# A change to a kernel

A Trainium2 kernel in Tile for eight cores. Each change is traced through the code before it is run; then its result is given, and at the end why.

## The reference

~~~python
import numpy as np
import jax
import jax.numpy as jnp
def _softmax(x, axis=-1):
    return jax.nn.softmax(x, axis=axis)
def _gelu(x):
    return jax.nn.gelu(x, approximate=True)
def _silu(x):
    return jax.nn.silu(x)
def _sigmoid(x):
    return jax.nn.sigmoid(x)
def _layernorm(x, axis=-1, eps=1e-5):
    m = jnp.mean(x, axis=axis, keepdims=True)
    v = jnp.var(x, axis=axis, keepdims=True)
    return (x - m) / jnp.sqrt(v + eps)
def _scatter_add(tgt, idx, src, axis=0):
    return tgt.at[idx].add(src)
def _segment_sum(src, seg, n):
    return jax.ops.segment_sum(src, seg, n)
kernel_name = 'mk_conv_seq_d1_conv_nchw256_4e88a3'
def setup_float32(seed: int = 0):
    np.random.seed(seed)
    _w = jnp.asarray
    def _rec_inputs():
        import jax
        import jax.numpy as jnp
        _gk = jax.random.key(0)
        x = -8.015e-05 + 0.9999 * jax.random.normal(jax.random.fold_in(_gk, 1), (32, 256, 80, 80), jnp.float32)
        return x
    x = _rec_inputs()
    def _L0_conv_setup():
        import jax, jax.numpy as jnp
        import numpy as np
        E = 4
        K = 2
        BN_EPS = 0.001
        def _silu(y):
            return y * jax.nn.sigmoid(y)
        def _bn_silu_nchw(y, g, b, m, v):
            scale = (g / jnp.sqrt(v + BN_EPS))[None, :, None, None]
            shift = (b - m * g / jnp.sqrt(v + BN_EPS))[None, :, None, None]
            return _silu(y * scale + shift)
        key = jax.random.key(0)
        ks = jax.random.split(key, 20)
        B, C1, C2, H, W = (32, 256, 256, 80, 80)
        c_ = C2 // 2
        s = 0.05
        return {'x': jax.random.normal(ks[0], (B, C1, H, W), jnp.float32), 'w1': jax.random.normal(ks[1], (c_, C1), jnp.float32) * s, 'bn1_g': jax.random.uniform(ks[2], (c_,), jnp.float32, 0.5, 1.5), 'bn1_b': jax.random.normal(ks[3], (c_,), jnp.float32) * s, 'bn1_m': jax.random.normal(ks[4], (c_,), jnp.float32) * s, 'bn1_v': jax.random.uniform(ks[5], (c_,), jnp.float32, 0.5, 1.5), 'router_w': jax.random.normal(ks[6], (E, c_), jnp.float32) * s, 'router_b': jax.random.normal(ks[7], (E,), jnp.float32) * s, 'ew': jax.random.normal(ks[8], (E, c_, c_, 3, 3), jnp.float32) * s, 'ebn_g': jax.random.uniform(ks[9], (E, c_), jnp.float32, 0.5, 1.5), 'ebn_b': jax.random.normal(ks[10], (E, c_), jnp.float32) * s, 'ebn_m': jax.random.normal(ks[11], (E, c_), jnp.float32) * s, 'ebn_v': jax.random.uniform(ks[12], (E, c_), jnp.float32, 0.5, 1.5), 'w3': jax.random.normal(ks[13], (C2, c_), jnp.float32) * s, 'bn3_g': jax.random.uniform(ks[14], (C2,), jnp.float32, 0.5, 1.5), 'bn3_b': jax.random.normal(ks[15], (C2,), jnp.float32) * s, 'bn3_m': jax.random.normal(ks[16], (C2,), jnp.float32) * s, 'bn3_v': jax.random.uniform(ks[17], (C2,), jnp.float32, 0.5, 1.5)}
    _L0_conv_all = _L0_conv_setup()
    _L0_conv_in = {k: v for k, v in _L0_conv_all.items() if k in ('w1', 'bn1_g', 'bn1_b', 'bn1_m', 'bn1_v', 'router_w', 'router_b', 'ew', 'ebn_g', 'ebn_b', 'ebn_m', 'ebn_v', 'w3', 'bn3_g', 'bn3_b', 'bn3_m', 'bn3_v', )}
    del _L0_conv_all
    return {
        "x": x,
        "L0_conv_w1": _L0_conv_in["w1"],
        "L0_conv_bn1_g": _L0_conv_in["bn1_g"],
        "L0_conv_bn1_b": _L0_conv_in["bn1_b"],
        "L0_conv_bn1_m": _L0_conv_in["bn1_m"],
        "L0_conv_bn1_v": _L0_conv_in["bn1_v"],
        "L0_conv_router_w": _L0_conv_in["router_w"],
        "L0_conv_router_b": _L0_conv_in["router_b"],
        "L0_conv_ew": _L0_conv_in["ew"],
        "L0_conv_ebn_g": _L0_conv_in["ebn_g"],
        "L0_conv_ebn_b": _L0_conv_in["ebn_b"],
        "L0_conv_ebn_m": _L0_conv_in["ebn_m"],
        "L0_conv_ebn_v": _L0_conv_in["ebn_v"],
        "L0_conv_w3": _L0_conv_in["w3"],
        "L0_conv_bn3_g": _L0_conv_in["bn3_g"],
        "L0_conv_bn3_b": _L0_conv_in["bn3_b"],
        "L0_conv_bn3_m": _L0_conv_in["bn3_m"],
        "L0_conv_bn3_v": _L0_conv_in["bn3_v"],
    }
def reference_float32(x, L0_conv_w1, L0_conv_bn1_g, L0_conv_bn1_b, L0_conv_bn1_m, L0_conv_bn1_v, L0_conv_router_w, L0_conv_router_b, L0_conv_ew, L0_conv_ebn_g, L0_conv_ebn_b, L0_conv_ebn_m, L0_conv_ebn_v, L0_conv_w3, L0_conv_bn3_g, L0_conv_bn3_b, L0_conv_bn3_m, L0_conv_bn3_v):
    import jax
    import jax.numpy as jnp
    def _L0_conv_ref(x, w1, bn1_g, bn1_b, bn1_m, bn1_v, router_w, router_b, ew, ebn_g, ebn_b, ebn_m, ebn_v, w3, bn3_g, bn3_b, bn3_m, bn3_v):
        import jax, jax.numpy as jnp
        import numpy as np
        E = 4
        K = 2
        BN_EPS = 0.001
        def _silu(y):
            return y * jax.nn.sigmoid(y)
        def _bn_silu_nchw(y, g, b, m, v):
            scale = (g / jnp.sqrt(v + BN_EPS))[None, :, None, None]
            shift = (b - m * g / jnp.sqrt(v + BN_EPS))[None, :, None, None]
            return _silu(y * scale + shift)
        B, C1, H, W = x.shape
        c_ = w1.shape[0]
        x_in = _bn_silu_nchw(jnp.einsum('bchw,oc->bohw', x, w1), bn1_g, bn1_b, bn1_m, bn1_v)
        tokens = x_in.transpose(0, 2, 3, 1).reshape(-1, c_)
        N = tokens.shape[0]
        logits = tokens @ router_w.T + router_b
        probs = jax.nn.softmax(logits, axis=-1)
        topw, topi = jax.lax.top_k(probs, K)
        topw = topw / jnp.sum(topw, axis=-1, keepdims=True)
        wd = jnp.zeros((N, E), tokens.dtype).at[jnp.arange(N)[:, None], topi].set(topw)
        center = ew[:, :, :, 1, 1]
        ye = jnp.einsum('nc,eoc->neo', tokens, center)
        inv = ebn_g / jnp.sqrt(ebn_v + BN_EPS)
        ye = _silu(ye * inv[None] + (ebn_b - ebn_m * inv)[None])
        out_moe = jnp.einsum('neo,ne->no', ye, wd)
        out_moe = out_moe.reshape(B, H, W, c_).transpose(0, 3, 1, 2)
        x_out = _bn_silu_nchw(jnp.einsum('bchw,oc->bohw', out_moe, w3), bn3_g, bn3_b, bn3_m, bn3_v)
        return x_out + x
    def _gn(v, G=32, eps=1e-5):
        B_, C_, H_, W_ = v.shape
        g = v.reshape(B_, G, C_ // G, H_, W_)
        m = jnp.mean(g, axis=(2, 3, 4), keepdims=True)
        s = jnp.var(g, axis=(2, 3, 4), keepdims=True)
        return ((g - m) / jnp.sqrt(s + eps)).reshape(v.shape)
    def _ln_c(v, eps=1e-6):
        m = jnp.mean(v, axis=1, keepdims=True)
        s = jnp.var(v, axis=1, keepdims=True)
        return (v - m) / jnp.sqrt(s + eps)
    def _ln_t(v, eps=1e-5):
        m = jnp.mean(v, axis=-1, keepdims=True)
        s = jnp.var(v, axis=-1, keepdims=True)
        return (v - m) / jnp.sqrt(s + eps)
    def _to_tokens(v):
        B_, C_, H_, W_ = v.shape
        return v.reshape(B_, C_, H_ * W_).transpose(0, 2, 1)
    def _from_tokens(t, like):
        B_, C_, H_, W_ = like.shape
        return t.transpose(0, 2, 1).reshape(B_, C_, H_, W_)
    x = _L0_conv_ref(x, L0_conv_w1, L0_conv_bn1_g, L0_conv_bn1_b, L0_conv_bn1_m, L0_conv_bn1_v, L0_conv_router_w, L0_conv_router_b, L0_conv_ew, L0_conv_ebn_g, L0_conv_ebn_b, L0_conv_ebn_m, L0_conv_ebn_v, L0_conv_w3, L0_conv_bn3_g, L0_conv_bn3_b, L0_conv_bn3_m, L0_conv_bn3_v)
    return x
_drawn_inputs = setup_float32
def setup_float32(seed=0):
    import zlib
    import numpy as np
    out = dict(_drawn_inputs(seed))
    spreads = {}
    factors = {'L0_conv_bn1_g': 3.337,
     'L0_conv_bn1_b': 8.0,
     'L0_conv_bn1_m': 8.0,
     'L0_conv_bn1_v': 4.463,
     'L0_conv_router_b': 6.003,
     'L0_conv_ebn_g': 4.929,
     'L0_conv_ebn_b': 8.0,
     'L0_conv_ebn_m': 7.935,
     'L0_conv_ebn_v': 8.0,
     'L0_conv_bn3_g': 4.229,
     'L0_conv_bn3_v': 7.827}
    for name, (base, spread) in spreads.items():
        noise = np.random.default_rng([zlib.crc32(name.encode()), seed]).standard_normal(out[name].shape)
        drawn = base * np.exp(spread * noise) if base else spread * noise
        out[name] = jnp.asarray(drawn.astype(out[name].dtype))
    for name, factor in factors.items():
        out[name] = (out[name] * factor).astype(out[name].dtype)
    return out
def setup_inputs():
    return {k: jnp.asarray(v).astype(jnp.bfloat16) for k, v in setup_float32(0).items()}
def reference(**inputs):
    out = reference_float32(**{k: v.astype(jnp.float32) for k, v in inputs.items()})
    return jax.tree.map(lambda v: v.astype(jnp.bfloat16), out)
~~~

## The kernel

This version passes the check below.

~~~python
from concourse import bass, mybir
from concourse.libnrt import PhysicalAddress, get_dma_mask_from_physical, logical_to_physical_core_id
from concourse.masks import make_identity
BF = mybir.dt.bfloat16
F32 = mybir.dt.float32
ALU = mybir.AluOpType
ACTF = mybir.ActivationFunctionType
AX = mybir.AxisListType
NB = 4
T = 800
H2 = 400
TT = 100
NT = T // TT
ROUNDS = 32
E = 4
EPS = 0.001
P0 = "L0_conv_"
def input_shard_spec():
    return {"x": (None, None, ("core_a", "core_b", "hbm"), None)}
def _pa(logical):
    return PhysicalAddress.from_phys(logical_to_physical_core_id(logical, 0))
def kernel(tc, ins, outs):
    nc = tc.nc
    out = outs[0]
    POOL = mybir.EngineType.Pool
    pid = nc.partition_id()
    is0 = pid == 0
    oo = out[:].rearrange("b (h c) y x -> b c h (y x)", h=2)
    xx = ins["x"][:].rearrange("b (h c) y x -> b c h (y x)", h=2)
    with (
        tc.sbuf_pool(name="const", bufs=1) as cp,
        tc.sbuf_pool(name="slots", bufs=1) as sp,
        tc.sbuf_pool(name="xin", bufs=4) as xp,
        tc.sbuf_pool(name="work", bufs=2) as wp,
        tc.sbuf_pool(name="fin", bufs=3) as fp,
        tc.sbuf_pool(name="route", bufs=2) as rp,
        tc.psum_pool(name="mm", bufs=3) as pp,
        tc.psum_pool(name="lg", bufs=2) as lp,
    ):
        ident = cp.tile([128, 128], BF, name="ident")
        make_identity(nc, ident[:])
        w1r = cp.tile([128, 256], BF, name="w1r")
        nc.sync.dma_start(out=w1r[:], in_=ins[P0 + "w1"][:])
        vec = cp.tile([28, 128], BF, name="vec")
        for i, n in enumerate(("bn1_g", "bn1_b", "bn1_m", "bn1_v")):
            nc.scalar.dma_start(out=vec[i:i + 1, :], in_=ins[P0 + n][:].unsqueeze(0))
        for i, n in enumerate(("ebn_g", "ebn_b", "ebn_m", "ebn_v")):
            nc.scalar.dma_start(out=vec[4 + 4 * i:8 + 4 * i, :], in_=ins[P0 + n][:])
        for i, n in enumerate(("bn3_g", "bn3_b", "bn3_m", "bn3_v")):
            nc.sync.dma_start(out=vec[20 + 2 * i:22 + 2 * i, :], in_=ins[P0 + n][:].rearrange("(h c) -> h c", h=2))
        rwr = cp.tile([4, 128], BF, name="rwr")
        nc.sync.dma_start(out=rwr[:], in_=ins[P0 + "router_w"][:])
        rbb = cp.tile([128, E], BF, name="rbb")
        nc.sync.dma_start(out=rbb[:], in_=ins[P0 + "router_b"][:].unsqueeze(0).to_broadcast([128, E]))
        ewr = cp.tile([128, E, 1152], BF, name="ewr")
        nc.scalar.dma_start(out=ewr[:], in_=ins[P0 + "ew"][:].rearrange("e o c a b -> o e (c a b)"))
        w3r = cp.tile([128, 2, 128], BF, name="w3r")
        nc.sync.dma_start(out=w3r[:], in_=ins[P0 + "w3"][:].rearrange("(h o) c -> o h c", h=2))
        def tr(dst, src, n, m):
            ps = lp.tile([128, 128], BF, name="tps", tag="lg")
            nc.tensor.transpose(ps[:m, :n], src, ident[:n, :n])
            nc.vector.tensor_copy(dst, ps[:m, :n])
        w1T = cp.tile([128, 2, 128], BF, name="w1T")
        for k in range(2):
            tr(w1T[:, k, :], w1r[:, k * 128:(k + 1) * 128], 128, 128)
        vt = cp.tile([128, 28], F32, name="vt")
        tr(vt[:], vec[:], 28, 128)
        rwT = cp.tile([128, E], BF, name="rwT")
        tr(rwT[:], rwr[:], 4, 128)
        ewc = cp.tile([128, E, 128], BF, name="ewc")
        nc.vector.tensor_copy(ewc[:], ewr[:].rearrange("o e (c k) -> o e c k", k=9)[:, :, :, 4])
        ewT = cp.tile([128, E, 128], BF, name="ewT")
        for e in range(E):
            tr(ewT[:, e, :], ewc[:, e, :], 128, 128)
        w3T = cp.tile([128, 2, 128], BF, name="w3T")
        for h in range(2):
            tr(w3T[:, h, :], w3r[:, h, :], 128, 128)
        sc = cp.tile([128, 7], F32, name="sc")
        sh = cp.tile([128, 7], F32, name="sh")
        var = cp.tile([128, 7], F32, name="var")
        for o, n, base in ((0, 1, 0), (1, 4, 4), (5, 2, 20)):
            nc.vector.tensor_scalar(out=var[:, o:o + n], in0=vt[:, base + 3 * n:base + 4 * n], scalar1=EPS, scalar2=None, op0=ALU.add)
        nc.scalar.activation(out=var[:], in_=var[:], func=ACTF.Sqrt)
        nc.vector.reciprocal(out=var[:], in_=var[:])
        for o, n, base in ((0, 1, 0), (1, 4, 4), (5, 2, 20)):
            s = slice(o, o + n)
            nc.vector.tensor_tensor(out=sc[:, s], in0=var[:, s], in1=vt[:, base:base + n], op=ALU.mult)
            nc.vector.tensor_tensor(out=sh[:, s], in0=sc[:, s], in1=vt[:, base + 2 * n:base + 3 * n], op=ALU.mult)
            nc.vector.tensor_tensor(out=sh[:, s], in0=vt[:, base + n:base + 2 * n], in1=sh[:, s], op=ALU.subtract)
        nc.vector.tensor_scalar(out=sc[:, 5:7], in0=sc[:, 5:7], scalar1=0.5, scalar2=None, op0=ALU.mult)
        rbt = cp.tile([128, NT, E], F32, name="rbt")
        for t in range(NT):
            nc.gpsimd.tensor_copy(rbt[:, t, :], rbb[:])
        tri = cp.tile([128, NT, E, E], F32, name="tri")
        nc.gpsimd.memset(tri[:], 0.0)
        for e in range(1, E):
            nc.gpsimd.memset(tri[:, :, e, 0:e], 1.0)
        slots = [sp.tile([128, 8, 2 * T], BF, name=f"slot{i}") for i in range(NB)]
        xts, xis, wds, yes, prs, fins = {}, {}, {}, {}, {}, {}
        def load(b):
            xts[b] = xt = xp.tile([128, 2, T], BF, name="xt")
            nc.sync.dma_start(out=xt[:], in_=xx[b])
        def conv(b):
            xt = xts[b]
            ps = pp.tile([128, 2, 512], F32, name="ps", tag="mm")
            for k in range(2):
                for j in range(2):
                    nc.tensor.matmul(ps[:, j, :H2], lhsT=w1T[:, k, :], rhs=xt[:, k, j * H2:(j + 1) * H2], start=(k == 0), stop=(k == 1))
            xis[b] = xi = wp.tile([128, T], BF, name="xi")
            nc.scalar.activation(out=xi[:].rearrange("p (j t) -> p j t", j=2), in_=ps[:, :, :H2], func=ACTF.Silu, scale=sc[:, 0:1], bias=sh[:, 0:1])
        def route(b):
            xi = xis[b]
            pl = lp.tile([128, NT, E], F32, name="pl", tag="lg")
            for t in range(NT):
                nc.tensor.matmul(pl[:TT, t, :], lhsT=xi[:, t * TT:(t + 1) * TT], rhs=rwT[:], start=True, stop=True)
            L = rp.tile([128, NT, E], F32, name="L")
            nc.vector.tensor_tensor(out=L[:TT], in0=pl[:TT], in1=rbt[:TT], op=ALU.add)
            lj = L[:TT].unsqueeze(2).to_broadcast([TT, NT, E, E])
            le = L[:TT].unsqueeze(3).to_broadcast([TT, NT, E, E])
            gt = rp.tile([128, NT, E, E], F32, name="gt")
            eq = rp.tile([128, NT, E, E], F32, name="eq")
            nc.vector.tensor_tensor(out=eq[:TT], in0=lj, in1=le, op=ALU.is_equal)
            nc.vector.tensor_tensor(out=gt[:TT], in0=lj, in1=le, op=ALU.is_gt)
            nc.vector.tensor_tensor(out=eq[:TT], in0=eq[:TT], in1=tri[:TT], op=ALU.mult)
            nc.vector.tensor_tensor(out=gt[:TT], in0=gt[:TT], in1=eq[:TT], op=ALU.add)
            rank = rp.tile([128, NT, E], F32, name="rank")
            nc.vector.tensor_reduce(out=rank[:TT], in_=gt[:TT], axis=AX.X, op=ALU.add)
            mask = rp.tile([128, NT, E], F32, name="mask")
            nc.vector.tensor_scalar(out=mask[:TT], in0=rank[:TT], scalar1=1.5, scalar2=None, op0=ALU.is_lt)
            ml = rp.tile([128, NT, E], F32, name="ml")
            nc.vector.tensor_tensor(out=ml[:TT], in0=mask[:TT], in1=L[:TT], op=ALU.mult)
            s2 = rp.tile([128, NT], F32, name="s2")
            nc.vector.tensor_reduce(out=s2[:TT], in_=ml[:TT], axis=AX.X, op=ALU.add)
            d = rp.tile([128, NT, E], F32, name="d")
            nc.vector.scalar_tensor_tensor(out=d[:TT], in0=s2[:TT].unsqueeze(2).to_broadcast([TT, NT, E]), scalar=-0.5, in1=L[:TT], op0=ALU.mult, op1=ALU.add)
            nc.scalar.activation(out=d[:TT], in_=d[:TT], func=ACTF.Tanh)
            wds[b] = wd = rp.tile([128, NT, E], BF, name="wd")
            nc.vector.scalar_tensor_tensor(out=wd[:TT], in0=d[:TT], scalar=1.0, in1=mask[:TT], op0=ALU.add, op1=ALU.mult)
        def expert(b, e):
            xi = xis[b]
            pe_ = pp.tile([128, 2, 512], F32, name="pe_", tag="mm")
            for j in range(2):
                nc.tensor.matmul(pe_[:, j, :H2], lhsT=ewT[:, e, :], rhs=xi[:, j * H2:(j + 1) * H2], start=True, stop=True)
            yes[b, e] = ye = wp.tile([128, T], BF, name="ye")
            nc.scalar.activation(out=ye[:].rearrange("p (j t) -> p j t", j=2), in_=pe_[:, :, :H2], func=ACTF.Silu, scale=sc[:, 1 + e:2 + e], bias=sh[:, 1 + e:2 + e])
        def weigh(b, e):
            if e == 0:
                prs[b] = wp.tile([128, E, T], BF, name="pr")
            wd, ye, pr = wds[b], yes[b, e], prs[b]
            pb = pp.tile([128, 2, 512], F32, name="pb", tag="mm")
            for t in range(NT):
                j, q = divmod(t, NT // 2)
                nc.tensor.matmul(pb[:, j, q * TT:(q + 1) * TT], lhsT=wd[:TT, t, e:e + 1].to_broadcast([TT, 128]), rhs=ident[:TT, :TT], start=True, stop=True)
            nc.vector.tensor_tensor(out=pr[:, e, :].rearrange("p (j t) -> p j t", j=2), in0=pb[:, :, :H2], in1=ye[:].rearrange("p (j t) -> p j t", j=2), op=ALU.mult)
        def last(b, h):
            if h == 0:
                fins[b] = fp.tile([128, 2, T], BF, name="fin")
            pr, fin, xt = prs[b], fins[b], xts[b]
            po = pp.tile([128, 2, 512], F32, name="po", tag="mm")
            for e in range(E):
                for j in range(2):
                    nc.tensor.matmul(po[:, j, :H2], lhsT=w3T[:, h, :], rhs=pr[:, e, j * H2:(j + 1) * H2], start=(e == 0), stop=(e == E - 1))
            so = wp.tile([128, T], BF, name="so")
            nc.scalar.activation(out=so[:].rearrange("p (j t) -> p j t", j=2), in_=po[:, :, :H2], func=ACTF.Silu, scale=sc[:, 5 + h:6 + h], bias=sh[:, 5 + h:6 + h])
            nc.vector.tensor_tensor(out=fin[:, h, :], in0=so[:], in1=xt[:, h, :], op=ALU.add)
        def compute(b):
            nxt = b + 1 < ROUNDS
            if b == 0:
                load(0)
                load(1)
                conv(0)
                route(0)
                expert(0, 0)
            if b + 2 < ROUNDS:
                load(b + 2)
            weigh(b, 0)
            expert(b, 1)
            if nxt:
                conv(b + 1)
            weigh(b, 1)
            expert(b, 2)
            if nxt:
                route(b + 1)
            weigh(b, 2)
            expert(b, 3)
            weigh(b, 3)
            if nxt:
                expert(b + 1, 0)
            last(b, 0)
            last(b, 1)
            return fins[b]
        with tc.collective(replica_groups=[list(range(8))], shared_outs=[s[:] for s in slots], sems=2 * NB) as cc:
            recv, ack = cc.sems[:NB], cc.sems[NB:]
            for b in range(ROUNDS):
                fin = compute(b)
                s = b % NB
                slot = slots[s]
                for arm in tc.SwitchCoreId([POOL], n=128):
                    r = arm.logical % 8
                    base = arm.logical - r
                    me = int(arm)
                    if r == 0:
                        if b == 0:
                            cc.wait_entry_barrier(synchronizes=[k[:] for k in slots])
                        total = 0
                        peers = []
                        free = 0xFFFF
                        for q in (4, 5, 6, 7, 1, 2, 3):
                            to = _pa(base + q)
                            mask = get_dma_mask_from_physical(me, to.phys)
                            total += bin(get_dma_mask_from_physical(to.phys, me)).count("1")
                            bit = 1 << ((mask & free).bit_length() - 1)
                            free &= ~bit
                            peers.append((to, bit))
                        if b >= NB:
                            to, bit = peers[0]
                            cc.remote_sem_update(ack[s], pid=to.pnc, routing_id=to.rid, dma_engine_mask=bit, release=[slot[:]])
                            cc.remote_dma_fused([
                                bass.RemoteDMATransfer(dma_engine_mask=bit, srcs=[], dsts=[bass.Dst(None, rid=to.rid, pnc=to.pnc, write_sem=ack[s].sem)])
                                for to, bit in peers[1:]
                            ])
                        cc.wait_inc(recv[s], total, acquire=[slot[:]])
                    else:
                        to = _pa(base)
                        mask = get_dma_mask_from_physical(me, to.phys)
                        if b >= NB:
                            cc.wait_inc(ack[s], 1, block_collective=True)
                        cc.remote_dma(slot[:, r], fin[:].rearrange("p h t -> p (h t)"), remote_sem=recv[s], pid=to.pnc, routing_id=to.rid, dma_engine_mask=mask)
                dst = oo[b].rearrange("c h (r t) -> c r h t", r=8)
                nc.sync.dma_start(out=dst[:, 0], in_=fin[:], cond=is0)
                for r in range(1, 8):
                    nc.sync.dma_start(out=dst[:, r], in_=slot[:, r].rearrange("c (h t) -> c h t", h=2), cond=is0)
~~~

## The check

Each version is built for the chip and then run in the instruction-level simulator with its race detector on. The run must end, and the outputs must be finite and agree with the reference within bounds. A version can fail by a data race, a semaphore race, a deadlock, NaN or inf, wrong values, a read of memory that it has not written, or a refusal by the build. The simulator fills memory that was never written with NaN and refuses most reads of bytes that still belong to an earlier tile. Tile gives a tile its slot at its first write; tiles of one tag take their slots in the order in which the code first writes them, while other ready work may be reordered; a deadlock over slots is found when the kernel is built.

## Change 1, to the kernel above

~~~diff
--- before.py
+++ after.py
@@ -11,12 +11,13 @@
 H2 = 400
 TT = 100
 NT = T // TT
+NX = 6
 ROUNDS = 32
 E = 4
 EPS = 0.001
 P0 = "L0_conv_"
 def input_shard_spec():
-    return {"x": (None, None, ("core_a", "core_b", "hbm"), None)}
+    return {}
 def _pa(logical):
     return PhysicalAddress.from_phys(logical_to_physical_core_id(logical, 0))
 def kernel(tc, ins, outs):
@@ -25,12 +26,13 @@
     POOL = mybir.EngineType.Pool
     pid = nc.partition_id()
     is0 = pid == 0
+    not0 = pid != 0
     oo = out[:].rearrange("b (h c) y x -> b c h (y x)", h=2)
     xx = ins["x"][:].rearrange("b (h c) y x -> b c h (y x)", h=2)
     with (
         tc.sbuf_pool(name="const", bufs=1) as cp,
         tc.sbuf_pool(name="slots", bufs=1) as sp,
-        tc.sbuf_pool(name="xin", bufs=4) as xp,
+        tc.sbuf_pool(name="xin", bufs=2) as xp,
         tc.sbuf_pool(name="work", bufs=2) as wp,
         tc.sbuf_pool(name="fin", bufs=3) as fp,
         tc.sbuf_pool(name="route", bufs=2) as rp,
@@ -95,18 +97,39 @@
         nc.gpsimd.memset(tri[:], 0.0)
         for e in range(1, E):
             nc.gpsimd.memset(tri[:, :, e, 0:e], 1.0)
+        xring = [sp.tile([128, 2, T], BF, name=f"xr{i}") for i in range(NX)]
         slots = [sp.tile([128, 8, 2 * T], BF, name=f"slot{i}") for i in range(NB)]
         xts, xis, wds, yes, prs, fins = {}, {}, {}, {}, {}, {}
         def load(b):
-            xts[b] = xt = xp.tile([128, 2, T], BF, name="xt")
-            nc.sync.dma_start(out=xt[:], in_=xx[b])
+            xts[b] = xt = xring[b % NX]
+            src = xx[b][:, :, bass.ds(pid * T, T)]
+            if b < NX:
+                nc.sync.dma_start(out=xt[:], in_=src)
+                return
+            nc.sync.dma_start(out=xt[:], in_=src, cond=not0)
+            xg = xp.tile([128, 2, T], BF, name="xg")
+            helper = 1 + b % 7
+            nc.sync.dma_start(out=xg[:], in_=xx[b][:, :, 0:T], cond=(pid == helper))
+            for arm in tc.SwitchCoreId([POOL], n=128):
+                r = arm.logical % 8
+                base = arm.logical - r
+                if r == 0:
+                    to = _pa(base + helper)
+                    bit = 1 << (get_dma_mask_from_physical(int(arm), to.phys).bit_length() - 1)
+                    n = bin(get_dma_mask_from_physical(to.phys, int(arm))).count("1")
+                    cc.remote_sem_update(xack, pid=to.pnc, routing_id=to.rid, dma_engine_mask=bit, release=[xt[:]])
+                    cc.wait_inc(xrecv[b % NX], n, acquire=[xt[:]])
+                elif r == helper:
+                    to = _pa(base)
+                    cc.wait_inc(xack, 1, block_collective=True)
+                    cc.remote_dma(xt[:].rearrange("p h t -> p (h t)"), xg[:].rearrange("p h t -> p (h t)"), remote_sem=xrecv[b % NX], pid=to.pnc, routing_id=to.rid, dma_engine_mask=get_dma_mask_from_physical(int(arm), to.phys))
         def conv(b):
             xt = xts[b]
             ps = pp.tile([128, 2, 512], F32, name="ps", tag="mm")
             for k in range(2):
                 for j in range(2):
                     nc.tensor.matmul(ps[:, j, :H2], lhsT=w1T[:, k, :], rhs=xt[:, k, j * H2:(j + 1) * H2], start=(k == 0), stop=(k == 1))
-            xis[b] = xi = wp.tile([128, T], BF, name="xi")
+            xis[b] = xi = fp.tile([128, T], BF, name="xi")
             nc.scalar.activation(out=xi[:].rearrange("p (j t) -> p j t", j=2), in_=ps[:, :, :H2], func=ACTF.Silu, scale=sc[:, 0:1], bias=sh[:, 0:1])
         def route(b):
             xi = xis[b]
@@ -163,70 +186,74 @@
             so = wp.tile([128, T], BF, name="so")
             nc.scalar.activation(out=so[:].rearrange("p (j t) -> p j t", j=2), in_=po[:, :, :H2], func=ACTF.Silu, scale=sc[:, 5 + h:6 + h], bias=sh[:, 5 + h:6 + h])
             nc.vector.tensor_tensor(out=fin[:, h, :], in0=so[:], in1=xt[:, h, :], op=ALU.add)
-        def compute(b):
-            nxt = b + 1 < ROUNDS
-            if b == 0:
-                load(0)
-                load(1)
-                conv(0)
-                route(0)
-                expert(0, 0)
-            if b + 2 < ROUNDS:
-                load(b + 2)
-            weigh(b, 0)
-            expert(b, 1)
-            if nxt:
-                conv(b + 1)
-            weigh(b, 1)
-            expert(b, 2)
-            if nxt:
-                route(b + 1)
-            weigh(b, 2)
-            expert(b, 3)
-            weigh(b, 3)
-            if nxt:
-                expert(b + 1, 0)
-            last(b, 0)
-            last(b, 1)
-            return fins[b]
-        with tc.collective(replica_groups=[list(range(8))], shared_outs=[s[:] for s in slots], sems=2 * NB) as cc:
-            recv, ack = cc.sems[:NB], cc.sems[NB:]
+        def send(b):
+            s = b % NB
+            slot, fin = slots[s], fins[b]
+            for arm in tc.SwitchCoreId([POOL], n=128):
+                r = arm.logical % 8
+                base = arm.logical - r
+                me = int(arm)
+                if r == 0:
+                    total = 0
+                    peers = []
+                    free = 0xFFFF
+                    for q in (4, 5, 6, 7, 1, 2, 3):
+                        to = _pa(base + q)
+                        mask = get_dma_mask_from_physical(me, to.phys)
+                        total += bin(get_dma_mask_from_physical(to.phys, me)).count("1")
+                        bit = 1 << ((mask & free).bit_length() - 1)
+                        free &= ~bit
+                        peers.append((to, bit))
+                    if b >= NB:
+                        to, bit = peers[0]
+                        cc.remote_sem_update(ack[s], pid=to.pnc, routing_id=to.rid, dma_engine_mask=bit, release=[slot[:]])
+                        cc.remote_dma_fused([
+                            bass.RemoteDMATransfer(dma_engine_mask=bit, srcs=[], dsts=[bass.Dst(None, rid=to.rid, pnc=to.pnc, write_sem=ack[s].sem)])
+                            for to, bit in peers[1:]
+                        ])
+                    cc.wait_inc(recv[s], total, acquire=[slot[:]])
+                else:
+                    to = _pa(base)
+                    mask = get_dma_mask_from_physical(me, to.phys)
+                    if b >= NB:
+                        cc.wait_inc(ack[s], 1, block_collective=True)
+                    cc.remote_dma(slot[:, r], fin[:].rearrange("p h t -> p (h t)"), remote_sem=recv[s], pid=to.pnc, routing_id=to.rid, dma_engine_mask=mask)
+            dst = oo[b].rearrange("c h (r t) -> c r h t", r=8)
+            nc.sync.dma_start(out=dst[:, 0], in_=fin[:], cond=is0)
+            for r in range(1, 8):
+                nc.sync.dma_start(out=dst[:, r], in_=slot[:, r].rearrange("c (h t) -> c h t", h=2), cond=is0)
+        with tc.collective(replica_groups=[list(range(8))], shared_outs=[s[:] for s in slots] + [x[:] for x in xring], sems=2 * NB + NX + 1) as cc:
+            recv, ack, xrecv, xack = cc.sems[:NB], cc.sems[NB:2 * NB], cc.sems[2 * NB:2 * NB + NX], cc.sems[2 * NB + NX]
+            for arm in tc.SwitchCoreId([POOL], n=128):
+                if arm.logical % 8 == 0:
+                    cc.wait_entry_barrier(synchronizes=[k[:] for k in slots])
+            for b in range(3):
+                load(b)
+            conv(0)
+            route(0)
+            expert(0, 0)
+            conv(1)
             for b in range(ROUNDS):
-                fin = compute(b)
-                s = b % NB
-                slot = slots[s]
-                for arm in tc.SwitchCoreId([POOL], n=128):
-                    r = arm.logical % 8
-                    base = arm.logical - r
-                    me = int(arm)
-                    if r == 0:
-                        if b == 0:
-                            cc.wait_entry_barrier(synchronizes=[k[:] for k in slots])
-                        total = 0
-                        peers = []
-                        free = 0xFFFF
-                        for q in (4, 5, 6, 7, 1, 2, 3):
-                            to = _pa(base + q)
-                            mask = get_dma_mask_from_physical(me, to.phys)
-                            total += bin(get_dma_mask_from_physical(to.phys, me)).count("1")
-                            bit = 1 << ((mask & free).bit_length() - 1)
-                            free &= ~bit
-                            peers.append((to, bit))
-                        if b >= NB:
-                            to, bit = peers[0]
-                            cc.remote_sem_update(ack[s], pid=to.pnc, routing_id=to.rid, dma_engine_mask=bit, release=[slot[:]])
-                            cc.remote_dma_fused([
-                                bass.RemoteDMATransfer(dma_engine_mask=bit, srcs=[], dsts=[bass.Dst(None, rid=to.rid, pnc=to.pnc, write_sem=ack[s].sem)])
-                                for to, bit in peers[1:]
-                            ])
-                        cc.wait_inc(recv[s], total, acquire=[slot[:]])
-                    else:
-                        to = _pa(base)
-                        mask = get_dma_mask_from_physical(me, to.phys)
-                        if b >= NB:
-                            cc.wait_inc(ack[s], 1, block_collective=True)
-                        cc.remote_dma(slot[:, r], fin[:].rearrange("p h t -> p (h t)"), remote_sem=recv[s], pid=to.pnc, routing_id=to.rid, dma_engine_mask=mask)
-                dst = oo[b].rearrange("c h (r t) -> c r h t", r=8)
-                nc.sync.dma_start(out=dst[:, 0], in_=fin[:], cond=is0)
-                for r in range(1, 8):
-                    nc.sync.dma_start(out=dst[:, r], in_=slot[:, r].rearrange("c (h t) -> c h t", h=2), cond=is0)
+                if b + 3 < ROUNDS:
+                    load(b + 3)
+                if b + 1 < ROUNDS:
+                    route(b + 1)
+                weigh(b, 0)
+                expert(b, 1)
+                if b:
+                    last(b - 1, 0)
+                weigh(b, 1)
+                expert(b, 2)
+                if b:
+                    last(b - 1, 1)
+                    send(b - 1)
+                weigh(b, 2)
+                expert(b, 3)
+                if b + 2 < ROUNDS:
+                    conv(b + 2)
+                weigh(b, 3)
+                if b + 1 < ROUNDS:
+                    expert(b + 1, 0)
+            last(ROUNDS - 1, 0)
+            last(ROUNDS - 1, 1)
+            send(ROUNDS - 1)
~~~

### Trace

1. Hunks in order.
 - `NX = 6`, and `input_shard_spec` returns `{}`, so `x` arrives whole, 6400 columns instead of 800.
 - `not0` is added; pool `xin` goes from 4 bufs to 2.
 - `xring` adds six `[128, 2, T]` tiles in `sp`.
 - `load` fills the ring. From b = 6 on, core 0 gets its block from a helper core through `xg`, `xack` and `xrecv`.
 - `xi` moves from `wp` (2) to `fp` (3).
 - `compute` is removed. The arms become `send(b)`, the entry barrier is hoisted, `shared_outs` gains the ring, and there are 15 semaphores.
 - The new loop runs `last(b-1)` and `send(b-1)` inside round b, with `conv` two rounds ahead and `route` one.

2. Does each core read the right columns? `oo` and `xx` view (y x) as 6400, and `dst` splits that into r blocks of 800. The slice `bass.ds(pid * T, T)` gives core 0 columns 0..799 and core 7 columns 5600..6399, in bounds. Block r of the output comes from core r's `fin`, and its x from block pid. This needs pid to equal `arm.logical % 8`. The passing code equates `pid == 0` with r == 0; the printed lines do not define the other values. With eight cores numbered 0..7 the two agree. The helper reads `xx[b][:, :, 0:T]`, which is core 0's block.

3. Who writes `xt` before `conv(b)` reads it? For b = 0..5 every core's sync DMA does. For b = 6, cores 1..7 write under `cond=not0`. Core 0 skips that write and reaches `cc.wait_inc(xrecv[0], n, acquire=[xt[:]])`. `n` counts the bits of the mask from helper to core 0, and the helper passes that same mask to `remote_dma`, so the counts match. The `acquire` makes `conv` and `last` on core 0 follow the arrival. Every byte is covered: `xt` and `xg` are both 2 × 800 bf16.

4. Is `xg` ever read unwritten? It is written only where pid == helper and read only in `elif r == helper`. At b = 6 the helper is 1 + 6 = 7; at b = 7 it is 1; at b = 12 it is 6; at b = 13 it is 7 again; at b = 31 it is 4. Elsewhere the skipped write has no reader. Two slots suffice, because each `remote_dma` reads its `xg` before the tile two loads later takes the slot.

5. Can the helper overwrite a ring tile core 0 still reads? `load(B)` reuses the tile of B-6. Its readers are `conv(B-6)` and both halves of `last(B-6)`. `load(6)` is issued at b = 3; `last(0, ...)` was issued at b = 1. For the last load, 31 at b = 28, `last(25)` was issued at b = 26. The update carries `release=[xt[:]]`, so it follows those reads, and the helper waits `xack` before sending. Each helper's own refill of `xt` is ordered by ordinary tile dependencies on its own core.

6. Can two increments meet one wait on the single `xack`? It is one semaphore per core, and core 0 updates only the helper's copy. Helper 7 gets updates for b = 6, 13, 20 and 27. Core 0 issues the b = 13 update after it has waited `xrecv[0]` for b = 6. That increment came from helper 7's DMA, issued after helper 7's own wait. So the first wait is complete before the second increment. The one-bit mask makes one increment against `wait_inc(xack, 1, ...)`.

7. The same for `xrecv[b % 6]`: index 0 serves b = 6 (helper 7) and b = 12 (helper 6). Helper 6 sends only after an update core 0 issues later than its wait for b = 6. Thus the different senders are chained through core 0. `recv` and `ack` keep their masks and counts: `ack[s]` starts at b = 4 in `send`, with seven peers and the old totals.

8. Does the hoisted barrier leave an unprotected remote write? Slots are still in `synchronizes` and the barrier precedes `send(0)` on core 0's Pool. The ring is not listed, but each remote ring write needs `xack` from core 0, which comes after that barrier. The first such update is at b = 3, after `send(0)` and `send(1)` were issued, whose receives required all peers. Whether the builder demands every shared output in `synchronizes` is not printed.

9. Do Pool waits form a cycle? At round b each core issues `load(b+3)`, then `send(b-1)`. Core 0's `load(6)` posts its update, then waits for helper 7. Helper 7 must first pass `send(1)`, and core 0's `send(1)` also comes earlier. For `send(5)`, core 0 posts acks for slot 1 before waiting, and peers need only those acks. Each cross-core wait is on the matching item in the same program, with core 0's post in front of its wait. On SP, the `xg` load may queue behind output DMAs of earlier sends, which depend only on earlier items. No cycle.

10. Do tag depths hold under the new order?
 - `xi`, 3 bufs: `conv(b+2)` at round b needs `xi` of b-1, whose last reader `expert(b-1, 3)` is earlier.
 - `pr`, 2 bufs: `weigh(2, 0)` needs `pr` of 0, read by `last(0, 1)` in round 1.
 - `wd`, 2 bufs: `route(2)` at b = 1 needs `wd` of 0, done at `weigh(0, 3)`.
 - `ye`, 2 bufs: at most two live, as `weigh(b, e)` precedes `expert(b, e+2)`.
 - `fin`, 3 bufs: written in `last(b-1, 0)` and sent the same round.
 - PSUM: tag `mm` is 3 × 2 banks and `lg` 2 banks, 8 in all. Each tile is drained by its own function.

11. Space: slots take 102,400 bytes and the ring 19,200, `xin` drops to 6,400, `xi` grows by 1,600. With about 15 KiB of constants, the rest is about 38 KB, far under the roughly 208 KiB usable that the Trainium skill's SBUF page gives.

12. Do the first and last trips line up? The prologue loads 0..2 and runs `conv(0)`, `route(0)`, `expert(0, 0)`, `conv(1)`. Round 0 loads 3 and routes 1, whose `xi` exists. At b = 29 `conv(31)` uses `load(31)` from b = 28. At b = 31 no load, route or conv remains, and `send(31)` follows both `last(31, ...)`. All 32 rounds are sent. Names `cc`, `xack` and `xrecv` in `load` are bound before its first call.

13. Weighing: no step ends in a fault. The riskiest access is the helper's remote write into core 0's ring tile, closed by `cc.remote_sem_update(xack, ..., release=[xt[:]])` before it and `acquire=[xt[:]]` after it. Residual doubt lies in pid numbering, the dynamic slice, and the ring's absence from the barrier's list. The forecast is a pass.

Verdict before the run: it passes the check (chance of passing: 75 in 100).

### Result

The version passed the check.

## Why change 1 passed

A near version gave wrong values:

~~~text
AssertionError: relative error 1.252544e+00 > 2e-2
assert 1.2525444353567756 < 0.02
~~~

From that version to this one:

~~~diff
--- before.py
+++ after.py
@@ -12,5 +12,5 @@
 TT = 100
 NT = T // TT
-NX = 4
+NX = 6
 ROUNDS = 32
 E = 4
~~~

The tightest place is how long a ring tile must live. Round b issues `load(b + 3)` first and only later `last(b - 1, 0)` and `last(b - 1, 1)`, which add `xt[:, h, :]` to the result. When `load(b + 3)` is issued, the inputs of rounds b-1 to b+2 are still needed. With the new one, that makes five live tiles.

`NX = 6` with `xring[b % NX]` covers this: `load(b + 3)` takes the tile of b-3, and `last(b - 3, 1)` was issued in round b-2. On core 0, `release=[xt[:]]` holds the ack until those reads are done, and `acquire=[xt[:]]` holds the later reads until the data arrives.

The near version differs only in `NX = 4`. There `load(b + 3)` takes the tile of b-1. At b = 1, `load(4)` writes `xring[0]`, and `last(0, 0)` then reads it under the name `xts[0]`. Tile keeps conflicting accesses in code order, so that read waits for the new data and adds the x of round 4.

Loads 4 to 31 do this to rounds 0 to 27, 28 of 32. Every access is ordered and finite, so the message is `relative error 1.252544e+00`, not a race. The rule comes from the code's issue order.

On a chip. No chip run of this version is shown, and a pass in the simulator leaves that open.

The trace in hindsight. The forecast was right. Step 5 decided it: `load(6)` at b = 3 against `last(0, ...)` at b = 1, and load 31 at b = 28 against `last(25)` at b = 26. Both recount correctly.

Step 6 is false in "after it has waited `xrecv[0]` for b = 6": that `wait_inc` holds no engine. The b = 13 update is held by `release=[xt[:]]` on `xring[1]`, behind the reads by `last(7, ...)`, which come after those of round 6.

Step 7 leans on the same wait in "later than its wait for b = 6": the b = 12 update is held by `release=[xt[:]]` on `xring[0]`, behind the reads of round 6 that did wait for the count.

Step 9 is false in "then waits for helper 7", for the same reason as step 6.

Step 8 draws an order from "whose receives required all peers" that the receives themselves do not give: those counts directly gate later users of the slots, and the ring's update is not one of them.

The doubts over pid numbering, the dynamic slice and the barrier's list rested on unprinted lines; the simulator accepts all three.

To carry over. When a ring of hand-indexed tiles replaces pool tiles and a late consumer moves into the next round, count the rounds from the load to the last read in issue order. Where every access is ordered, as here, a ring that is too short gives finite, wrong values that no race detector reports.
